# A change to a kernel

A Trainium2 kernel in raw Bass. Each change is traced through the code before it is run; then its result is given, and at the end why.

## The inputs

From the reference program:

~~~python
kernel_name = 'mk_perceiver_d2_seqx_r8_8d0760'
~~~

The reference program's inputs, by name, type and shape:

~~~text
x: float32 [32, 64, 256]
ctx_512: float32 [32, 1601, 64]
L0_xattn_Wq: float32 [256, 256]
L0_xattn_Wkv_expand: float32 [512, 64]
L0_xattn_Wout: float32 [256, 256]
L0_attn_Wq: float32 [256, 256]
L0_attn_bq: float32 [256]
L0_attn_Wk: float32 [256, 256]
L0_attn_bk: float32 [256]
L0_attn_Wv: float32 [256, 256]
L0_attn_bv: float32 [256]
L0_attn_Wo: float32 [256, 256]
L0_attn_bo: float32 [256]
L0_ffn_w1: float32 [1024, 256]
L0_ffn_w2: float32 [256, 1024]
L1_xattn_Wq: float32 [2048, 256]
L1_xattn_w_kc_q: float32 [16, 128, 192]
L1_xattn_w_kc_kv: float32 [16, 128, 64]
L1_xattn_W_qr: float32 [16, 192, 64]
L1_xattn_W_kr: float32 [16, 64, 64]
L1_xattn_Wo: float32 [256, 2048]
L1_attn_Wq: float32 [256, 256]
L1_attn_Wk: float32 [256, 256]
L1_attn_Wv: float32 [256, 256]
L1_attn_Wo: float32 [256, 256]
L1_ffn_gate_w: float32 [16, 256]
L1_ffn_sgate_w: float32 [1, 256]
L1_ffn_w13: float32 [16, 352, 256]
L1_ffn_w2: float32 [16, 256, 176]
L1_ffn_shared_gate_up_w: float32 [1408, 256]
L1_ffn_shared_down_w: float32 [256, 704]
~~~

## The kernel

This version passes the check below. Parts that the changes do not touch are left out, as marked.

~~~python
import math
from contextlib import ExitStack
import numpy as np
import concourse.bass as bass
from concourse import mybir
F32 = mybir.dt.float32
F32R = mybir.dt.float32r
BF16 = mybir.dt.bfloat16
ALU = mybir.AluOpType
ACT = mybir.ActivationFunctionType
AX = mybir.AxisListType
P = 128
B, S, D = 32, 64, 256
NT = B * S // P
DC = D // P
H, DH = 16, 16
# ... lines 17 to 20 left out
SK = 1601
DCX = 64
# ... lines 23 to 28 left out
        self.engine, self.sem, self.base, self.n = engine, sem, 0, 0
# ... lines 30 to 39 left out
def rounds(engine, first, order, start=lambda r: None):
# ... lines 41 to 53 left out
def small_attention(nc, sb, pb, sem, kind, name, w, x_all, const, nth, steps_before):
    ident, identb, maskb, head4, onesbd = (const[k] for k in ("ident", "identb", "maskb", "head4", "onesbd"))
    G = range(SLOTS)
    before = nth * NT
# ... lines 58 to 66 left out
    prob = [sb(f"{name}_prob{g}", [P, H, S]) for g in G]
    rmax = [sb(f"{name}_rmax{g}", [P, H]) for g in G]
    probT = [sb(f"{name}_probT{g}", [P, NP, P]) for g in G]
    rden = [sb(f"{name}_rden{g}", [P, D]) for g in G]
# ... lines 71 to 97 left out
    s_exp = sem("attention_exp")
# ... lines 99 to 103 left out
    s_x = sem("attention_x_updated")
# ... lines 105 to 111 left out
    def is_first(r):
        return isinstance(r, int) and r == 0
    with nc.Block() as block:
        @block.gpsimd
        def _(pool):
# ... lines 117 to 120 left out
            with pool.Fori(0, ROUNDS) as r:
# ... lines 122 to 131 left out
                if kind == "bias":
                    for g in G:
                        x = x_all[:, bass.ds(r * SLOTS + g, 1), :]
                        pool.wait_ge(s_xn, r * SLOTS + before + g + 1)
                        pool.tensor_tensor(x, x, added[:, :].unsqueeze(1), ALU.add).then_inc(s_xb, 1)
        @block.tensor
        def _(pe):
# ... lines 139 to 182 left out
            def scores(r, g):
                pe.wait_ge(s_x, LEAD + r * SLOTS + before)
# ... lines 185 to 189 left out
                for c in range(DC):
                    for u in range(2):
                        rows = slice(S * u, S * u + S)
                        for b in range(2):
                            last = pe.matmul(score[g][S * b:S * b + S, u, c * D:(c + 1) * D],
                                             qT[g][rows, c, b * S:(b + 1) * S], kbd[g][rows, c, :, b * S:(b + 1) * S],
                                             start=False, stop=(c == DC - 1), skip_group_check=True)
                last.then_inc(s_sc, 1)
            def turn_probs(r, g):
                pe.wait_ge(s_exp, r * SLOTS + before + g + 1)
                for j in range(NP):
                    last = pe.transpose(score[g][:, j // 4, (j % 4) * P:(j % 4 + 1) * P],
                                        prob[g][:, 2 * j:2 * j + 2, :], ident[:, :])
# ... lines 203 to 232 left out
        def _(act):
# ... lines 234 to 257 left out
            def exps(r, g):
                act.wait_ge(s_shift, r * SLOTS + before + g + 1)
                act.activation(prob[g][:, :, :], prob[g][:, :, :], ACT.Exp, scale=DH ** -0.5).then_inc(s_exp, 1)
# ... lines 261 to 267 left out
        def _(dve):
            step = Steps(dve, s_dve)
            if nth == 0:
                dve.sem_inc(s_x, LEAD)
            if kind == "bias":
                dve.wait_ge(s_bo, 1)
                dve.tensor_tensor(added[:, :], front[0][:, 0:D], w["bo"][:, :], ALU.add).then_inc(s_boc, 1)
            def normalise(r, slot):
                if slot:
# ... lines 277 to 281 left out
                for g in G:
                    dve.tensor_scalar(mv[g][:, 1:2], mv[g][:, 1:2], EPS, None, ALU.add).then_inc(s_var, 1)
# ... lines 284 to 287 left out
            def keep_qk(r, g):
# ... lines 289 to 291 left out
                if kind == "bias":
                    dve.tensor_tensor(qk[g][:, :], front[g][:, :], w["bqk"][:, :], ALU.add).then_inc(s_qkc, 1)
                else:
# ... lines 295 to 300 left out
                    dve.tensor_tensor(qk[g][:, :], t1[g][:, :], t2[g][:, :], ALU.add).then_inc(s_qkc, 1)
            def shift(r, g):
# ... lines 303 to 305 left out
                dve.tensor_tensor(prob[g][:, :, :], sc, rmax[g][:, :].unsqueeze(2).broadcast_to([P, H, S]),
                                  ALU.subtract).then_inc(s_shift, 1)
            def scale_heads(r, g):
                dve.wait_ge(s_o, r * SLOTS + before + g + 1)
                step.done(dve.reciprocal(rden[g][:, :], score[g][:, 0, D:2 * D]))
                dve.tensor_tensor(headsT[g][:, :, :], score[g][:, 0, 0:D].rearrange("p (c t) -> p c t", c=DC),
                                  rden[g][:, :].rearrange("p (c t) -> p c t", c=DC), ALU.mult).then_inc(s_on, 1)
            def update_x(r, g):
# ... lines 314 to 317 left out
                dve.tensor_tensor(x, score[g][:, 1, 0:D].unsqueeze(1), x, ALU.add).then_inc(s_x, 1)
# ... lines 319 to 326 left out
CP = CH // 2
QW = CP * S
SKP = 1608
KQ = SKP // 4
KC = 402
NKC = SKP // KC
NKT = -(-SK // P)
NSUM = NKT - 1
PIECES = 16
def context_weights(sb, prep_sb, a):
    kept = (sb("cx_wbig", [P, DC, CP, 2 * CQ]), sb("cx_mw", [P, CP, 2, 3, DCX]), sb("cx_wvo", [P, CP, D]))
    shapes = {"wq": [P, CH, D], "wkcq": [P, CH, CQ], "wqrT": [DCX, CH, 2, CQ], "wkrT": [DCX, CH, DCX],
              "wkckv": [P, CH, DCX], "woT": [P, CH, D]}
    raw = {key: prep_sb(f"cx_{key}", shape) for key, shape in shapes.items()}
    return kept, raw, [(raw[key][tuple(slice(None) for _ in shape)], a[f"cx_{key}"])
                       for key, shape in shapes.items()]
def absorb_weights(nc, sem, raw, wbig, mw, wvo):
    wq, wkcq, wqrT, wkrT, wkckv, woT = (raw[key] for key in ("wq", "wkcq", "wqrT", "wkrT", "wkckv", "woT"))
    with ExitStack() as prep:
        bank = [prep.enter_context(nc.psum_tensor(f"cx_prep{i}", [P, 512], F32)) for i in range(8)]
        s_made = sem("cx_prep_made")
        s_dve = sem("cx_prep_kept_dve")
        s_act = sem("cx_prep_kept_act")
        def big(pe, o, n):
            j, c = divmod(n, DC)
            for e in range(2):
                last = pe.matmul(o[:, e * CQ:(e + 1) * CQ], wq[:, 2 * j + e, c * P:(c + 1) * P],
                                 wkcq[:, 2 * j + e, :], start=True, stop=True)
            return last
        def rotated(pe, o, j):
            for cs in range(2):
                for e, tile, rows, cols in ((0, 0, slice(0, P), slice(0, P)), (0, 1, slice(0, 64), slice(P, CQ)),
                                            (1, 1, slice(64, P), slice(P, CQ)), (1, 2, slice(0, P), slice(0, P))):
                    at = (cs * 3 + tile) * DCX
                    last = pe.matmul(o[rows, at:at + DCX], wqrT[:, 2 * j + e, cs, cols], wkrT[:, 2 * j + e, :],
                                     start=True, stop=True)
            return last
        def values(pe, o, j):
            for e in range(2):
                last = pe.matmul(o[DCX * e:DCX * e + DCX, 0:D], wkckv[:, 2 * j + e, :], woT[:, 2 * j + e, :],
                                 start=True, stop=True)
            return last
        jobs = [(big, n, wbig[:, n % DC, n // DC, :], 2 * CQ) for n in range(CP * DC)]
        jobs += [(rotated, j, mw[:, j, :, :, :], 6 * DCX) for j in range(CP)]
        jobs += [(values, j, wvo[:, j, :], D) for j in range(CP)]
        with nc.Block() as block:
            @block.tensor
            def _(pe):
                for n, (product, j, _, _) in enumerate(jobs):
                    if n >= 8:
                        pe.wait_ge(s_act if n % 2 else s_dve, (n - 8) // 2 + 1)
                    product(pe, bank[n % 8], j).then_inc(s_made, 1)
            @block.vector
            def _(dve):
                for n, (_, _, kept, w) in enumerate(jobs):
                    if n % 2 == 0:
                        dve.wait_ge(s_made, n + 1)
                        dve.tensor_copy(kept, bank[n % 8][:, 0:w]).then_inc(s_dve, 1)
            @block.scalar
            def _(act):
                for n, (_, _, kept, w) in enumerate(jobs):
                    if n % 2 == 1:
                        act.wait_ge(s_made, n + 1)
                        act.copy(kept, bank[n % 8][:, 0:w]).then_inc(s_act, 1)
def context_attention(nc, sb, pb, sem, a, x_all, const, wbig, mw, wvo):
    ident = const["ident"]
    tab = sb("cx_tab", [P, 2, 3, S])
    kcos = sb("cx_kcos", [DCX, SKP])
    ksin = sb("cx_ksin", [DCX, SKP])
    ctx = sb("cx_ctx", [DCX, SKP])
    ctxr = sb("cx_ctxr", [DCX, SKP])
    kr = sb("cx_kr", [DCX, SKP])
    k1 = [sb(f"cx_k1{i}", [P, SKP], F32R) for i in range(2)]
    k2 = [sb(f"cx_k2{i}", [P, SKP], F32R) for i in range(2)]
    kv = [sb(f"cx_kv{i}", [P, NKT, DCX]) for i in range(2)]
    q1 = [sb(f"cx_q1{i}", [P, 2, CP, S], F32R) for i in range(2)]
    q2 = [sb(f"cx_q2{i}", [P, 2, CP, S], F32R) for i in range(2)]
    qs = sb("cx_qs", [DCX, 2, CP, S])
    stats = sb("cx_stats", [P, 6])
    mv = sb("cx_mv", [P, 3])
    rstd = sb("cx_rstd", [P, 1])
    xn = sb("cx_xn", [P, D])
    xnT = sb("cx_xnT", [P, DC, P])
# ... lines 410 to 423 stand in the diff
    st = [pb(f"cx_st{e}", [P, 512]) for e in range(2)]
    av = pb("cx_av", [P, 512])
    misc = pb("cx_misc", [P, 512])
    load(nc, sem("cx_loaded"), [(tab[:, :, :, :], a["cx_tab"]), (kcos[:, :], a["cx_kcos"]),
                                (ksin[:, :], a["cx_ksin"])])
    s_set = sem("cx_padding_set")
    s_one = sem("cx_ones_set")
    s_ctx = sem("cx_context_loaded")
    s_rope = sem("cx_context_turned")
    s_kr = sem("cx_keys_summed")
    s_k1 = sem("cx_kh_kept")
    s_k2 = sem("cx_k2_kept")
    s_kl = sem("cx_kl_kept")
    s_kt = sem("cx_keys_transposed")
    s_kv = sem("cx_kv_kept")
    s_var = sem("cx_variance")
    s_rstd = sem("cx_rstd_made")
    s_xn = sem("cx_normalised")
    s_xT = sem("cx_x_turned")
    s_xTc = sem("cx_xT_kept")
    s_big = sem("cx_big_queries")
    s_rot = sem("cx_queries_rotated")
    s_eff = sem("cx_queries_made")
    s_q1a = sem("cx_even_q1_kept")
    s_q2a = sem("cx_even_q2_kept")
    s_q1b = sem("cx_odd_q1_kept")
    s_q2b = sem("cx_odd_q2_kept")
    s_mx = sem("cx_max_scores")
    s_mr = sem("cx_max_reduced")
    s_nm = sem("cx_negated_max")
    s_row = sem("cx_max_row")
    s_rowk = sem("cx_max_row_kept")
# ... lines 456 to 462 stand in the diff
    s_hd = sem("cx_heads_scaled")
    s_out = sem("cx_out")
    s_x = sem("cx_x_updated")
    s_dve = sem("cx_dve_step")
    def nk(kt):
        return min(P, SK - kt * P)
    HEADS_AT = 2
    OUT_AT = 4
    TURN_AT = 6
    ROWS_AT = NKT - 3
    SUM_AT = (8, 9, 11, 12)
    def pieces(e, kt, third):
        start, end = 3 * (5 if e else 3), 3 * ROWS_AT
        first = lambda k: min(max(0, -(-(k - start) * PIECES // (end - start))), PIECES)
        return range(first(3 * kt + third), first(3 * kt + third + 1))
    def slot(kt):
        return kt % RING if kt < NKT - 1 else RING
    def batches(engine, before, batch):
        before()
        batch(0, 0, 0, True, True)
        with engine.Fori(0, NT - 2) as t:
            batch(2 * t + 1, t, 1, True, True)
            batch(2 * t + 2, t + 1, 0, True, True)
        batch(B - 3, NT - 2, 1, True, True)
        batch(B - 2, NT - 1, 0, False, True)
        batch(B - 1, NT - 1, 1, False, False)
    def is_first(n):
        return isinstance(n, int) and n == 0
    with nc.Block() as block:
        @block.sync
        def _(sp):
            def fetch(n):
                sp.dma_start(ctx[:, :], a["cx_ctxT"][bass.ds(n, 1), :, :]).then_inc(s_ctx, 16)
                sp.dma_start(ctxr[:, :], a["cx_ctxrT"][bass.ds(n, 1), :, :]).then_inc(s_ctx, 16)
            fetch(0)
            with sp.Fori(1, B) as n:
                sp.wait_ge(s_kr, n * NKC)
                fetch(n)
        @block.gpsimd
        def _(pool):
            def rotate(n, c):
                cols = slice(c * KC, (c + 1) * KC)
                if c == 0:
                    pool.wait_ge(s_ctx, 32 * n + 32)
                pool.tensor_tensor(ctx[:, cols], ctx[:, cols], kcos[:, cols], ALU.mult)
                pool.tensor_tensor(ctxr[:, cols], ctxr[:, cols], ksin[:, cols], ALU.mult).then_inc(s_rope, 1)
            def root(t):
                pool.wait_ge(s_var, t + 1)
# ... lines 511 to 524 stand in the diff
                    pool.memset(q2[i][DCX:P, :, :, :].bitcast(F32), 0.0).then_inc(s_set, 1)
                pool.wait_ge(s_set, 4)
                for i in range(2):
                    pool.memset(k2[i][DCX:DCX + 1, :].bitcast(F32), 1.0).then_inc(s_set, 1)
                pool.wait_ge(s_set, 6)
                root(0)
                for n in range(2):
                    for c in range(NKC):
                        rotate(n, c)
            def batch(n, t, e, more, next):
                for kt in range(1, NKT):
                    add(n, kt)
                    if more and kt % 2 == 1 and 3 <= kt < 3 + 2 * NKC:
                        rotate(n + 2, kt // 2 - 1)
                    if more and e == 0 and kt == ROWS_AT:
                        root(t + 1)
            batches(pool, before, batch)
        @block.tensor
        def _(pe):
            def turn_keys(n, q):
                pe.wait_ge(s_kr, (n + 1) * NKC)
                if q == 1:
                    pe.wait_ge(s_kv, 2 * n + 1)
                for kt in range(8 * q, min(8 * q + 8, NKT)):
                    o, keys = misc[0:nk(kt), (kt % 8) * DCX:(kt % 8 + 1) * DCX], kr[:, kt * P:kt * P + nk(kt)]
                    if kt == 8 * q:
                        pe.matmul(o, keys, ident[0:DCX, 0:DCX], start=True, stop=True)
                    else:
                        last = pe.transpose(o, keys, ident[0:DCX, 0:DCX])
                last.then_inc(s_kt, 1)
            def turn_x(t):
                pe.wait_ge(s_xn, t + 1)
                if not is_first(t):
                    pe.wait_ge(s_mr, 2 * t * PIECES)
                for c in range(DC):
                    last = pe.transpose(mx[0][:, 0, c * P:(c + 1) * P], xn[:, c * P:(c + 1) * P], ident[:, :])
                last.then_inc(s_xT, 1)
            def big(t, j):
                if j == 0:
                    pe.wait_ge(s_xTc, t + 1)
                if j >= 2:
                    pe.wait_ge(s_rot, t * CP + j - 1)
                for tile in range(3):
                    for c in range(DC):
                        last = pe.matmul(mx[j % 2][:, 0, tile * P:(tile + 1) * P],
                                         wbig[:, c, j, tile * P:(tile + 1) * P], xnT[:, c, :],
                                         start=(c == 0), stop=(c == DC - 1))
                last.then_inc(s_big, 1)
            def effective(t, j):
                pe.wait_ge(s_rot, t * CP + j + 1)
                at = (j % 4) * P
                for cs in range(2):
                    for i in range(2):
                        for e in range(2):
                            tile = (0, 2)[e] if i == 0 else 1
                            rows = slice(0, P) if i == 0 else slice(64 * e, 64 * e + 64)
                            last = pe.matmul(mx[j // 4][DCX * e:DCX * e + DCX, 1, at:at + P],
                                             mw[rows, j, cs, tile, :], turn[j % 2][rows, cs, tile, :, :],
                                             start=(cs == 0 and i == 0), stop=(cs == 1 and i == 1))
                last.then_inc(s_eff, 1)
            def queries(t, j):
                if 2 <= j < CP + 2:
                    effective(t, j - 2)
                if j < CP:
                    big(t, j)
            def max_scores(t, n, e, i):
                b = i % 2
                if i == 0:
                    pe.wait_ge(s_kl, n + 1)
                    pe.wait_ge(s_k2, n + 1)
                    if e == 0:
                        pe.wait_ge(s_q1a, 2 * t + 2)
                        pe.wait_ge(s_q2a, 2 * t + 2)
                    else:
                        pe.wait_ge(s_q1b, t + 1)
                        pe.wait_ge(s_q2b, t + 1)
                if not (is_first(n) and i < 2):
                    pe.wait_ge(s_mr, n * PIECES + max(i - 1, 0))
                q = q1[e][:, :, :, :].rearrange("p e j s -> p (e j s)")[:, (i // 2) * P:(i // 2 + 1) * P]
                for h in range(2):
                    lo = (2 * b + h) * KQ
                    last = pe.matmul(mx[b][:, h, 0:KQ], q, k1[e][:, lo:lo + KQ], start=True, stop=True)
                last.then_inc(s_mx, 1)
            def max_rows(n, p):
                if p == 0:
                    pe.wait_ge(s_nm, n + 1)
                    pe.wait_ge(s_kv, 2 * n + 2)
                else:
                    pe.wait_ge(s_rowk, 2 * n + 1)
                for i in range(4):
                    for part, (w, lo) in enumerate(((nmh, True), (nml, False))):
                        last = pe.matmul(misc[0:1, i * P:(i + 1) * P], w[:, 4 * p + i:4 * p + i + 1], identb[:, :],
                                         start=(part == 0), stop=(part == 1))
                last.then_inc(s_row, 1)
            def scores(n, e, kt, p):
                keys = slice(kt * P, kt * P + nk(kt))
                g = 2 * kt + p
                if not (is_first(n) and g < 2):
                    pe.wait_ge(s_exp, n * 2 * NKT + g - 1)
                if g == 0:
                    pe.wait_ge(s_rowk, 2 * n + 2)
                pe.matmul(st[p][0:nk(kt), :], k1[e][:, keys], q1[e][:, p, :, :], start=True, stop=False)
                pe.matmul(st[p][0:nk(kt), :], k2[e][:, keys], q2[e][:, p, :, :], start=False, stop=True)\
                    .then_inc(s_st, 1)
            def values(n, e, kt):
                pe.wait_ge(s_exp, n * 2 * NKT + 2 * kt + 2)
                if kt == 0:
                    pe.wait_ge(s_kv, 2 * n + 2)
                    if not is_first(n):
                        pe.wait_ge(s_avk, n)
                for p in range(2):
                    last = pe.matmul(av[DCX * p:DCX * p + DCX, :], kv[e][0:nk(kt), kt, :],
# ... lines 637 to 647 stand in the diff
                for j in range(CP):
                    last = pe.matmul(misc[:, 0:D], heads[:, j, :, :], wvo[:, j, :],
                                     start=(j == 0), stop=(j == CP - 1))
                last.then_inc(s_out, 1)
            def before():
                pe.wait_ge(s_set, 6)
                pe.wait_ge(s_one, 1)
                turn_keys(0, 0)
                turn_keys(0, 1)
                turn_x(0)
                for j in range(CP + 2):
                    queries(0, j)
                for i in range(PIECES):
                    max_scores(0, 0, 0, i)
                max_rows(0, 0)
                max_rows(0, 1)
                scores(0, 0, 0, 0)
                scores(0, 0, 0, 1)
            def batch(n, t, e, more, next):
                for kt in range(NKT):
                    if kt == 0 and more and e == 1:
                        turn_x(t + 1)
                    for third in range(3):
                        if third == 2:
                            values(n, e, kt)
                        elif kt + 1 < NKT:
                            scores(n, e, kt + 1, third)
                        elif next:
                            scores(n + 1, 1 - e, 0, third)
                        if more and e == 1 and third < 2 and kt <= CP // 2:
                            queries(t + 1, 2 * kt + third)
                        if next:
                            for i in pieces(e, kt, third):
                                max_scores(t + e, n + 1, 1 - e, i)
                    if kt == 0 and not is_first(n):
                        denominators(n - 1)
                    if kt == OUT_AT and e == 0 and not is_first(n):
                        out(t - 1)
                    if kt in (TURN_AT, TURN_AT + 1) and next:
                        if kt == TURN_AT and not is_first(n):
                            if e == 0:
                                pe.wait_ge(s_x, t)
                            else:
                                pe.wait_ge(s_hd, n)
                        turn_keys(n + 1, kt - TURN_AT)
                    if kt in (ROWS_AT, ROWS_AT + 1) and next:
                        max_rows(n + 1, kt - ROWS_AT)
            batches(pe, before, batch)
            denominators(B - 1)
            out(NT - 1)
        @block.scalar
        def _(act):
            def keep_keys(n, e, k, s_k):
                act.wait_ge(s_kr, (n + 1) * NKC)
                if not isinstance(n, int) or n >= 2:
                    act.wait_ge(s_st, (n - 1) * 2 * NKT)
                act.copy(k[e][0:DCX, :], kr[:, :]).then_inc(s_k, 1)
            def keep_kv(n, e, q):
                act.wait_ge(s_kt, 2 * n + q + 1)
                if q == 0:
                    if not isinstance(n, int) or n >= 2:
                        act.wait_ge(s_av, (n - 1) * NKT)
                    act.copy(kv[e][:, 0:8, :], misc[:, :]).then_inc(s_kv, 1)
                else:
                    m = nk(NKT - 1)
                    act.copy(kv[e][:, 8:NKT - 1, :], misc[:, 0:(NKT - 9) * DCX])
                    act.copy(kv[e][0:m, NKT - 1, :], misc[0:m, (NKT - 9) * DCX:(NKT - 8) * DCX]).then_inc(s_kv, 1)
            def keep_x(t):
                act.wait_ge(s_xT, t + 1)
                act.copy(xnT[:, :, :], mx[0][:, 0, 0:D]).then_inc(s_xTc, 1)
            def keep_queries(t, g):
                act.wait_ge(s_eff, t * CP + 4 * g + 4)
                if g == 0 and not is_first(t):
                    act.wait_ge(s_st, (2 * t - 1) * 2 * NKT)
                    act.wait_ge(s_q2b, t)
                for e in range(2):
                    q = mx[g][DCX * e:DCX * e + DCX, 1, :].rearrange("p (j b s) -> p j b s", b=2, s=S)
                    for up in range(2):
                        act.copy(q1[0][DCX * up:DCX * up + DCX, e, 4 * g:4 * g + 4, :], q[:, :, 0, :])
                    last = act.copy(qs[:, e, 4 * g:4 * g + 4, :], q[:, :, 1, :])
                last.then_inc(s_q1a, 1)
            def odd_queries(t):
                if not is_first(t):
                    act.wait_ge(s_st, 2 * t * 2 * NKT)
                for up in range(2):
                    last = act.copy(q1[1][DCX * up:DCX * up + DCX, :, :, :], qs[:, :, :, :])
                last.then_inc(s_q1b, 1)
            def exps(n, kt):
                rows = slice(0, nk(kt))
                for p in range(2):
                    act.wait_ge(s_st, n * 2 * NKT + 2 * kt + p + 1)
                    if p == 0 and not (is_first(n) and (kt < RING or kt == NKT - 1)):
                        if kt == NKT - 1:
                            use, m = n - 1, NKT - 1
                        elif kt < RING:
                            use, m = n - 1, NKT - 1 - RING + kt
# ... lines 744 to 751 stand in the diff
                act.copy(q2[e][DCX:DCX + 1, p, :, :], misc[0:1, :]).then_inc(s_rowk, 1)
            def keep_summed(n):
                act.wait_ge(s_av, (n + 1) * NKT)
                if not is_first(n):
                    act.wait_ge(s_hd, n)
                act.copy(summed[:, :, :], av[:, :]).then_inc(s_avk, 1)
            def before():
                act.wait_ge(s_set, 6)
                keep_keys(0, 0, k1, s_k1)
                keep_keys(0, 0, k2, s_k2)
                keep_kv(0, 0, 0)
                keep_kv(0, 0, 1)
                keep_x(0)
                for g in range(2):
                    keep_queries(0, g)
                keep_rows(0, 0, 0)
                keep_rows(0, 0, 1)
            def batch(n, t, e, more, next):
                for kt in range(NKT):
                    exps(n, kt)
                    if kt == 0 and not is_first(n):
                        keep_summed(n - 1)
                    if kt == 0 and more and e == 1:
                        keep_x(t + 1)
                    if kt == 0 and e == 0:
                        odd_queries(t)
                    if kt == 0 and next:
                        keep_keys(n + 1, 1 - e, k1, s_k1)
                    if kt == 1 and next:
                        keep_keys(n + 1, 1 - e, k2, s_k2)
                    if kt in (3, 4) and more and e == 1:
                        keep_queries(t + 1, kt - 3)
                    if kt in (TURN_AT + 1, TURN_AT + 2) and next:
                        keep_kv(n + 1, 1 - e, kt - TURN_AT - 1)
                    if kt in (ROWS_AT + 1, ROWS_AT + 2) and next:
                        keep_rows(n + 1, 1 - e, kt - ROWS_AT - 1)
            batches(act, before, batch)
            keep_summed(B - 1)
        @block.vector
        def _(dve):
            step = Steps(dve, s_dve)
            def sum_keys(n, c):
                cols = slice(c * KC, (c + 1) * KC)
                dve.wait_ge(s_rope, n * NKC + c + 1)
                if c == 0 and not is_first(n):
                    dve.wait_ge(s_k2, n)
                    dve.wait_ge(s_kt, 2 * n)
                    dve.wait_ge(s_kl, n)
                dve.tensor_tensor(kr[:, cols], ctx[:, cols], ctxr[:, cols], ALU.add).then_inc(s_kr, 1)
            def keep_kl(n, e):
                dve.wait_ge(s_k1, n + 1)
                dve.wait_ge(s_kr, (n + 1) * NKC)
                dve.tensor_tensor(k1[e][DCX:P, :], kr[:, :], k1[e][0:DCX, :].bitcast(F32), ALU.subtract)\
                    .then_inc(s_kl, 1)
            def normalise(t, base):
                step.start(base)
                x = x_all[:, bass.ds(t, 1), :]
                step.done(dve.bn_stats(stats[:, :], x))
                dve.memset(mv[:, 2:3], 0.0)
                step.done(dve.bn_aggr(mv[:, 0:2], stats[:, :]))
                dve.tensor_scalar(mv[:, 1:2], mv[:, 1:2], EPS, None, ALU.add).then_inc(s_var, 1)
                dve.wait_ge(s_rstd, t + 1)
                if not is_first(t):
                    dve.wait_ge(s_xT, t)
                dve.tensor_scalar(xn[:, :], x, mv[:, 0:1], rstd[:, 0:1], ALU.subtract, ALU.mult).then_inc(s_xn, 1)
            def rotate(t, j):
                dve.wait_ge(s_big, t * CP + j + 1)
                if j >= 2:
                    dve.wait_ge(s_eff, t * CP + j - 1)
                q = mx[j % 2][:, 0, 0:3 * P].rearrange("p (m b s) -> p m b s", b=2, s=S)
                for cs in range(2):
                    last = dve.tensor_tensor(turn[j % 2][:, cs, :, :, :], q,
                                             tab[:, cs, :, :].unsqueeze(2).broadcast_to([P, 3, 2, S]), ALU.mult)
                last.then_inc(s_rot, 1)
            def split(t, g):
                dve.wait_ge(s_q1a, 2 * t + g + 1)
                for e in range(2):
                    q = mx[g][DCX * e:DCX * e + DCX, 1, :].rearrange("p (j b s) -> p j b s", b=2, s=S)
                    last = dve.tensor_tensor(q2[0][0:DCX, e, 4 * g:4 * g + 4, :], q[:, :, 0, :],
                                             q1[0][0:DCX, e, 4 * g:4 * g + 4, :].bitcast(F32), ALU.subtract)
                last.then_inc(s_q2a, 1)
            def odd_queries(t):
                dve.wait_ge(s_q1b, t + 1)
                dve.tensor_tensor(q2[1][0:DCX, :, :, :], qs[:, :, :, :], q1[1][0:DCX, :, :, :].bitcast(F32),
                                  ALU.subtract).then_inc(s_q2b, 1)
            def reduce_max(n, i):
                dve.wait_ge(s_mx, n * PIECES + i + 1)
                dve.tensor_reduce(mhalf[:, i // 2, i % 2:i % 2 + 1], mx[i % 2][:, :, 0:KQ], AX.XY, ALU.max)\
                    .then_inc(s_mr, 1)
            def negate_max(n, base):
                step.start(base)
                dve.wait_ge(s_mr, (n + 1) * PIECES)
# ... lines 844 to 867 stand in the diff
                x = x_all[:, bass.ds(t, 1), :]
                dve.tensor_tensor(x, misc[:, 0:D].unsqueeze(1), x, ALU.add).then_inc(s_x, 1)
            def before():
                dve.memset(ones[:, :], 1.0)
                dve.tensor_copy(identb[:, :], ident[:, :]).then_inc(s_one, 1)
                normalise(0, 0)
                for c in range(NKC):
                    sum_keys(0, c)
                keep_kl(0, 0)
                for j in range(CP):
                    rotate(0, j)
                    if j == 5:
                        split(0, 0)
                split(0, 1)
                for c in range(NKC):
                    sum_keys(1, c)
                for i in range(PIECES):
                    reduce_max(0, i)
                negate_max(0, 2)
            def batch(n, t, e, more, next):
# ... lines 888 to 895 stand in the diff
                            for i in pieces(e, kt, third):
                                reduce_max(n + 1, i)
                    if kt == 0 and e == 0:
                        odd_queries(t)
                    if kt == 1 and next:
                        keep_kl(n + 1, 1 - e)
                    if kt in (HEADS_AT, HEADS_AT + 1) and not is_first(n):
                        invert(n - 1, kt - HEADS_AT)
                        if kt == HEADS_AT + 1:
                            scale_heads(n - 1, 1 - e)
                    if kt in (3, 4) and more and e == 1:
                        split(t + 1, kt - 3)
                    if kt == OUT_AT + 1 and e == 0 and not is_first(n):
                        update_x(t - 1)
                    if more and kt in SUM_AT:
                        sum_keys(n + 2, SUM_AT.index(kt))
                    if more and e == 0 and kt == ROWS_AT:
                        normalise(t + 1, base + (2 if next else 0))
                    if next and kt == ROWS_AT - 1:
                        negate_max(n + 1, base)
            batches(dve, before, batch)
            invert(B - 1, 0)
            invert(B - 1, 1)
            scale_heads(B - 1, 1)
            update_x(NT - 1)
def context_layout(inp, a, rows, spread):
    f = np.float32
    a["cx_wq"] = inp["L1_xattn_Wq"].reshape(CH, CK, D).transpose(1, 0, 2)
    odd = np.concatenate([np.arange(P, CQ), np.arange(P)])
    wkcq = inp["L1_xattn_w_kc_q"].transpose(1, 0, 2)
    a["cx_wkcq"] = np.stack([wkcq[:, 0::2], wkcq[:, 1::2][:, :, odd]], axis=2).reshape(CK, CH, CQ)
    wqr = inp["L1_xattn_W_qr"]
    a["cx_wqrT"] = np.stack([wqr, np.roll(wqr, HALF, axis=1)], axis=1).transpose(3, 0, 1, 2)
    a["cx_wkrT"] = inp["L1_xattn_W_kr"].transpose(2, 0, 1)
    a["cx_wkckv"] = inp["L1_xattn_w_kc_kv"].transpose(1, 0, 2)
    a["cx_woT"] = inp["L1_xattn_Wo"].reshape(D, CH, CK).transpose(2, 1, 0)
    def angles(n, dim):
        inv = f(1.0) / f(10000.0) ** (np.arange(0, dim, 2, dtype=f) / f(dim))
        g = np.arange(n, dtype=f)[:, None] * inv[None, :].astype(f)
        return np.repeat(np.cos(g), 2, axis=1).astype(f), np.repeat(np.sin(g), 2, axis=1).astype(f)
    cos, sin = angles(S, CQ)
    sin = np.roll(sin, HALF, axis=1) * np.where(np.arange(CQ) < HALF, 1.0, -1.0).astype(f)
    tab = np.stack([cos.T, sin.T], axis=0)
    lo, hi = tab[:, 0:P], tab[:, P:CQ]
    a["cx_tab"] = np.stack([lo, np.concatenate([hi, hi], axis=1), lo], axis=2).transpose(1, 0, 2, 3)
    cos, sin = angles(SK, DCX)
    sin = sin * np.where(np.arange(DCX) < DCX // 2, -1.0, 1.0).astype(f)
    at = np.minimum(np.arange(SKP), SK - 1)
    a["cx_kcos"], a["cx_ksin"] = cos[at].T, sin[at].T
    ctxT = inp["ctx_512"][:, at, :].transpose(0, 2, 1)
    a["cx_ctxT"] = ctxT
    a["cx_ctxrT"] = np.roll(ctxT, DCX // 2, axis=1)
def quantise_rows(dve, step, rows, q_out, amax, inv, back, tmp, signal):
    step.each(lambda g: dve.tensor_reduce(amax[g], rows[g], AX.X, ALU.max, apply_absolute_value=True))
    step.each(lambda g: dve.tensor_scalar(amax[g], amax[g], 1e-5, None, ALU.max))
    for g in range(SLOTS):
        dve.tensor_scalar(back[g], amax[g], 1.0 / 127.0, None, ALU.mult)
    step.each(lambda g: dve.reciprocal(inv[g], amax[g]))
    step.each(lambda g: dve.tensor_scalar(inv[g], inv[g], 127.0, None, ALU.mult))
    step.each(lambda g: dve.tensor_scalar(tmp[g], rows[g], inv[g], ROUND, ALU.mult, ALU.add))
    step.each(lambda g: dve.tensor_scalar(tmp[g], tmp[g], ROUND, 127.0, ALU.subtract, ALU.min))
    for g in range(SLOTS):
        dve.tensor_scalar(q_out[g], tmp[g], -128.0, None, ALU.max).then_inc(signal, 1)
def quantised_mlp(nc, sb, pb, sem, a, x_all, const, sem_later, later):
    ident = const["ident"]
    name = "f0"
    G = range(SLOTS)
    FC = FF // P
    w1T = sb("f0_w1T", [P, DC, FF], BF16)
    w2T = sb("f0_w2T", [P, FC, D], BF16)
    s1row = sb("f0_s1row", [P, FF])
    s2row = sb("f0_s2row", [P, D])
    identb = sb("f0_identb", [P, P], BF16)
    with ExitStack() as prep:
        def psb(nm, shape, dt=F32):
            return prep.enter_context(nc.sbuf_tensor(nm, shape, dt))
        def ppb(nm, shape, dt=F32):
            return prep.enter_context(nc.psum_tensor(nm, shape, dt))
        w1 = psb("f0_w1", [P, FC, D])
        w2 = psb("f0_w2", [P, DC, FF])
# ... lines 976 to 980 left out
        ones = psb("f0_ones", [P, P])
# ... lines 982 to 989 left out
        with nc.Block() as block:
            @block.vector
            def _(dve):
                step = Steps(dve, s_step)
                dve.memset(ones[:, :], 1.0)
                dve.tensor_copy(identb[:, :], ident[:, :])
                for w, q, lo, n, width in ((w1, q1, 0, FC, D), (w2, q2, FC, DC, FF)):
                    sc, rc = asum[:, lo:lo + n], rec[:, lo:lo + n]
                    step.done(dve.tensor_reduce(sc, w[:, :, :], AX.X, ALU.add, apply_absolute_value=True))
                    step.done(dve.tensor_scalar(sc, sc, 1.0 / width, 1e-5, ALU.mult, ALU.max))
                    step.done(dve.reciprocal(rc, sc))
                    step.done(dve.tensor_tensor(w[:, :, :], w[:, :, :], rc.unsqueeze(2).broadcast_to([P, n, width]),
                                                ALU.mult))
                    step.done(dve.tensor_scalar(w[:, :, :], w[:, :, :], ROUND, ROUND, ALU.add, ALU.subtract))
# ... lines 1004 to 1014 left out
            def _(pe):
# ... lines 1016 to 1020 left out
                for i in range(FC):
                    pe.matmul(s1ps[:, i * P:(i + 1) * P], ones[:, :], diag[:, i, :], start=True, stop=True)
                for i in range(DC):
                    last = pe.matmul(s2ps[:, i * P:(i + 1) * P], ones[:, :], diag[:, FC + i, :], start=True, stop=True)
# ... lines 1025 to 1053 left out
    s_x = sem("f0_x_updated")
    s_dve = sem("f0_dve_step")
    steps_ahead, dve_steps = 9, 16
    with nc.Block() as block:
# ... lines 1058 to 1065 left out
        def _(pe):
# ... lines 1067 to 1071 left out
            def up_product(r, g):
                pe.wait_ge(s_y1Tc, r * SLOTS + g + 1)
                if not (isinstance(r, int) and r == 0):
# ... lines 1075 to 1085 left out
            def down_product(r, g):
                pe.wait_ge(s_y2Tc, r * SLOTS + g + 1)
                if not (isinstance(r, int) and r == 0):
                    pe.wait_ge(s_x, r * SLOTS)
# ... lines 1090 to 1106 left out
        def _(dve):
            step = Steps(dve, s_dve)
            def normalise(r, slot):
                if slot:
# ... lines 1111 to 1115 left out
                for g in G:
                    dve.tensor_scalar(mv[g][:, 1:2], mv[g][:, 1:2], EPS, None, ALU.add).then_inc(s_var, 1)
# ... lines 1118 to 1127 left out
            def quantise_hidden(r, slot):
                if slot:
# ... lines 1130 to 1134 left out
            def update_x(r, g):
# ... lines 1136 to 1141 left out
                for g in G:
                    x = x_all[:, bass.ds(r * SLOTS + g, 1), :]
                    dve.tensor_tensor(x, tmp[g][:, 0:D].unsqueeze(1), x, ALU.add).then_inc(s_x, 1)
# ... lines 1145 to 1155 left out
    before = sb("moe_before", [P, E, E])
# ... lines 1157 to 1160 left out
def experts_mlp(nc, sb, pb, sem, x_all, const, wgu, wd, wr, before):
# ... lines 1162 to 1176 left out
    RING = 3
# ... lines 1178 to 1183 left out
    acc = pb("moe_acc", [P, 512])
# ... lines 1185 to 1201 left out
    s_acc = sem("moe_down")
    s_x = sem("moe_x_updated")
# ... lines 1204 to 1211 left out
    with nc.Block() as block:
# ... lines 1213 to 1224 left out
        def _(pe):
# ... lines 1226 to 1257 left out
            def down(t, q):
                pe.wait_ge(s_turnc, LEAD + t * NQ + q + 1)
                if q == 0:
                    pe.wait_ge(s_x, LEAD + t)
                for k in range(4 * q, 4 * q + 4):
                    n = min(P, NF - k * P)
                    last = pe.matmul(acc[:, 0:D], hidT[q % 2][0:n, k % 4, :], wd[0:n, k, :],
                                     start=(k == 0), stop=(k == NFC - 1))
                if q == NQ - 1:
                    last.then_inc(s_acc, 1)
# ... lines 1268 to 1320 left out
        def _(dve):
            step = Steps(dve, s_dve)
            dve.sem_inc(s_hid, LEAD)
            dve.sem_inc(s_x, LEAD)
            def normalise(t, g):
# ... lines 1326 to 1329 left out
                dve.tensor_scalar(mv[g][:, 1:2], mv[g][:, 1:2], EPS, None, ALU.add).then_inc(s_var, 1)
# ... lines 1331 to 1337 left out
            def coefficients(t, g):
                dve.wait_ge(s_rx, t + 1)
                dve.tensor_scalar(rw[g][:, E:E + 1], rw[g][:, E:E + 1], 1.0, None, ALU.add)
                step.done(dve.reciprocal(rsum[g][:, :], rsum[g][:, :]))
                dve.reciprocal(coef[g][:, E:E + 1], rw[g][:, E:E + 1])
# ... lines 1343 to 1348 left out
                step.done(dve.tensor_tensor(ahead[g][:, :, :], ahead[g][:, :, :], equal[g][:, :, :], ALU.add))
                step.done(dve.tensor_reduce(rank[g][:, :], ahead[g][:, :, :], AX.X, ALU.add))
# ... lines 1351 to 1361 left out
            def update_x(t):
                dve.wait_ge(s_acc, t + 1)
                x = x_all[:, bass.ds(t, 1), :]
                dve.tensor_tensor(x, acc[:, 0:D].unsqueeze(1), x, ALU.add).then_inc(s_x, 1)
# ... lines 1366 to 1380 left out
def more_layout(inp, a, rows, spread):
    context_layout(inp, a, rows, spread)
# ... lines 1383 to 1385 left out
    a["moe_wr"] = rows(np.concatenate([inp["L1_ffn_gate_w"], inp["L1_ffn_sgate_w"]], axis=0))
# ... lines 1387 to 1412 left out
def attention_weights(sb, a, phase, kind):
# ... lines 1414 to 1423 left out
    return w, [(w[key][tuple(slice(None) for _ in shape)], a[f"{phase}_{key}"]) for key, shape in shapes.items()]
# ... lines 1425 to 1427 left out
        def sem(name):
            if name not in semaphores:
                semaphores[name] = whole.enter_context(nc.semaphore(name))
            return semaphores[name]
        def holder(stack):
            def sb(name, shape, dt=F32):
                return stack.enter_context(nc.sbuf_tensor(name, shape, dt))
# ... lines 1435 to 1437 left out
        sb, _ = holder(whole)
# ... lines 1439 to 1492 left out
def _layout(inp):
    f = np.float32
    def rows(m):
# ... lines 1496 to 1511 left out
    a["a0_q"] = rows(inp["L0_xattn_Wq"])
# ... lines 1513 to 1515 left out
    a["a0_o"] = rows(inp["L0_xattn_Wout"])
    for ph, src in (("a1", "L0_attn"), ("a2", "L1_attn")):
        a[f"{ph}_qk"] = np.concatenate([rows(inp[f"{src}_Wq"]), rows(inp[f"{src}_Wk"])], axis=2)
        a[f"{ph}_v"] = halves(rows(inp[f"{src}_Wv"]))
        a[f"{ph}_o"] = rows(inp[f"{src}_Wo"])
# ... lines 1521 to 1528 left out
    more_layout(inp, a, rows, spread)
# ... lines 1530 to 1541 left out
~~~

## The check

Each version is built for the chip and then run in the instruction-level simulator with its race detector on. The run must end, and the outputs must be finite and agree with the reference within bounds. A version can fail by a data race, a semaphore race, a deadlock, NaN or inf, wrong values, a read of memory that it has not written, or a refusal by the build. The simulator fills memory that was never written with NaN and refuses most reads of bytes that still belong to an earlier tile.

## Change 1, to the kernel above

~~~diff
--- before.py
+++ after.py
@@ -410,14 +410,13 @@
     turn = [sb(f"cx_turn{i}", [P, 2, 3, 2, S]) for i in range(2)]
     RING = 3
     prob = [sb(f"cx_prob{i}", [P, 2, QW]) for i in range(RING + 1)]
-    acc = [sb(f"cx_acc{e}", [P, QW]) for e in range(2)]
+    acc = sb("cx_acc", [P, 2, QW])
     ones = sb("cx_ones", [P, DCX])
     identb = sb("cx_identb", [P, P], BF16)
     mhalf = sb("cx_mhalf", [P, PIECES // 2, 2])
     nmax = sb("cx_nmax", [P, PIECES // 2])
     nmh = sb("cx_nmh", [P, PIECES // 2], BF16)
     nml = sb("cx_nml", [P, PIECES // 2], BF16)
-    rden = sb("cx_rden", [P, QW])
     summed = sb("cx_summed", [P, CP, S])
     heads = sb("cx_heads", [P, CP, 2, S])
     mx = [pb(f"cx_mx{i}", [P, 2, 512]) for i in range(2)]
@@ -456,7 +455,7 @@
     s_st = sem("cx_scores")
     s_exp = sem("cx_exp")
     s_av = sem("cx_values_added")
-    s_acc = [sem("cx_even_sum"), sem("cx_odd_sum")]
+    s_acc = sem("cx_exp_sum")
     s_sum = sem("cx_denominators")
     s_rcp = sem("cx_reciprocals")
     s_avk = sem("cx_summed_kept")
@@ -511,14 +510,13 @@
                 pool.tensor_tensor(rstd[:, :], mv[:, 1:2], const["minus_half"][:, 0:1], ALU.pow).then_inc(s_rstd, 1)
             def add(n, kt):
                 rows = slice(0, nk(kt))
-                pool.wait_ge(s_exp, n * 2 * NKT + 2 * kt + 1)
+                pool.wait_ge(s_exp, n * 2 * NKT + 2 * kt + 2)
                 if kt == 1:
                     pool.wait_ge(s_sum, n)
                 else:
-                    pool.wait_ge(s_acc[0], n * NSUM + kt - 1)
-                sofar = prob[0][rows, 0, :] if kt == 1 else acc[0][rows, :]
-                pool.tensor_tensor(acc[0][rows, :], sofar, prob[slot(kt)][rows, 0, :], ALU.add)\
-                    .then_inc(s_acc[0], 1)
+                    pool.wait_ge(s_acc, n * NSUM + kt - 1)
+                sofar = prob[0][rows, :, :] if kt == 1 else acc[rows, :, :]
+                pool.tensor_tensor(acc[rows, :, :], sofar, prob[slot(kt)][rows, :, :], ALU.add).then_inc(s_acc, 1)
             def before():
                 for i in range(2):
                     pool.memset(k2[i][DCX:P, :].bitcast(F32), 0.0).then_inc(s_set, 1)
@@ -637,11 +635,12 @@
                                      prob[slot(kt)][0:nk(kt), p, :], start=(kt == 0), stop=(kt == NKT - 1))
                 last.then_inc(s_av, 1)
             def denominators(n):
-                for p in range(2):
-                    pe.wait_ge(s_acc[p], (n + 1) * NSUM)
+                pe.wait_ge(s_acc, (n + 1) * NSUM)
+                if isinstance(n, int) and n > 0:
+                    pe.wait_ge(*((s_hd, n) if n % 2 else (s_x, n // 2)))
                 pe.wait_ge(s_rowk, min(2 * n + 4, 2 * B) if isinstance(n, int) else 2 * n + 4)
                 for p in range(2):
-                    last = pe.matmul(misc[DCX * p:DCX * p + DCX, :], ones[:, :], acc[p][:, :], start=True, stop=True)
+                    last = pe.matmul(misc[DCX * p:DCX * p + DCX, :], ones[:, :], acc[:, p, :], start=True, stop=True)
                 last.then_inc(s_sum, 1)
             def out(t):
                 pe.wait_ge(s_hd, 2 * t + 2)
@@ -744,8 +743,7 @@
                         else:
                             use, m = n, kt - RING
                         act.wait_ge(s_av, use * NKT + m + 1)
-                        for s in s_acc:
-                            act.wait_ge(s, use * NSUM + max(m, 1))
+                        act.wait_ge(s_acc, use * NSUM + max(m, 1))
                     act.activation(prob[slot(kt)][rows, p, :], st[p][rows, :], ACT.Exp).then_inc(s_exp, 1)
             def keep_rows(n, e, p):
                 act.wait_ge(s_row, 2 * n + p + 1)
@@ -844,24 +842,14 @@
                 step.done(dve.tensor_reduce(nmax[:, :], mhalf[:, :, :], AX.X, ALU.max, negate=True))
                 step.done(dve.tensor_copy(nmh[:, :], nmax[:, :]))
                 dve.tensor_tensor(nml[:, :], nmax[:, :], nmh[:, :], ALU.subtract).then_inc(s_nm, 1)
-            def add(n, kt):
-                rows = slice(0, nk(kt))
-                dve.wait_ge(s_exp, n * 2 * NKT + 2 * kt + 2)
-                if kt == 1:
-                    dve.wait_ge(s_sum, n)
-                else:
-                    dve.wait_ge(s_acc[1], n * NSUM + kt - 1)
-                sofar = prob[0][rows, 1, :] if kt == 1 else acc[1][rows, :]
-                dve.tensor_tensor(acc[1][rows, :], sofar, prob[slot(kt)][rows, 1, :], ALU.add)\
-                    .then_inc(s_acc[1], 1)
             def invert(n, half):
                 dve.wait_ge(s_sum, n + 1)
                 cols = slice(half * QW // 2, (half + 1) * QW // 2)
-                dve.reciprocal(rden[:, cols], misc[:, cols]).then_inc(s_rcp, 1)
+                dve.reciprocal(misc[:, cols], misc[:, cols]).then_inc(s_rcp, 1)
             def scale_heads(n, e):
                 dve.wait_ge(s_rcp, 2 * n + 2)
                 dve.wait_ge(s_avk, n + 1)
-                dve.tensor_tensor(heads[:, :, e, :], summed[:, :, :], rden[:, :].rearrange("p (j s) -> p j s", s=S),
+                dve.tensor_tensor(heads[:, :, e, :], summed[:, :, :], misc[:, :].rearrange("p (j s) -> p j s", s=S),
                                   ALU.mult).then_inc(s_hd, 1)
             def update_x(t):
                 dve.wait_ge(s_out, t + 1)
@@ -888,8 +876,6 @@
                 base = 4 + 6 * t + (4 if e else 0)
                 for kt in range(NKT):
                     for third in range(3):
-                        if third == 1 and kt:
-                            add(n, kt)
                         if third < 2 and more and e == 1 and kt < CP // 2:
                             rotate(t + 1, 2 * kt + third)
                         if next:
~~~

### Trace

1. The diff in order.
 - `acc` goes from two [P, QW] SBUF tiles to one [P, 2, QW] tile, and `rden` goes away.
 - `s_acc` goes from a list of two semaphores to one.
 - The pool `add` waits for `2 * kt + 2` and adds both halves of `prob` into `acc`.
 - `denominators` waits on the single `s_acc`, gains a wait on `s_hd` or `s_x` for Python-int n > 0, and reads `acc[:, p, :]`.
 - `exps` waits on the single `s_acc`.
 - The vector `add` and its call are removed; `invert` writes its reciprocal back into `misc`; `scale_heads` reads `misc`.

2. Sizes. NKT = ceil(1601/128) = 13, NSUM = 12, nk(12) = 65. Queries are kept as two groups of four, so CP = 8 and QW = 8·64 = 512; `misc` is one [P, 512] bank. SBUF use falls by one QW row. `prob[i]` is [P, 2, QW], so `acc[rows, :, :]`, `sofar` and `prob[slot(kt)][rows, :, :]` agree in shape. All are in SBUF, legal for GpSimd.

3. Does the pool add read finished exponentials? `exps` increments `s_exp` once per p, so after (n, kt, 1) the count is n·26 + 2kt + 2, exactly the new wait. For n = 0: kt = 1 waits 4, kt = 7 waits 16, kt = 12 waits 26. At kt = 1 all 128 rows of both halves are written from `prob[0]` and `prob[1]`, so the 65-row trip at kt = 12 finds the rest filled, and the denominator matmul over all P rows reads written bytes. Successive adds are ordered by `s_acc, n * NSUM + kt - 1`. Batch n's first add waits `s_sum` ≥ n, after the matmul of batch n−1 has read `acc`. This closes.

4. Can `exps` overwrite a `prob` slot still being summed? Add m is increment use·12 + m, and `prob[0]` is read by the kt = 1 add, hence `max(m, 1)`. At kt = 3 the wait is n·12 + 1; at kt = 0 of batch n, m = 9 gives (n−1)·12 + 9, the last user of slot 0; at kt = 12, m = 12. One increment now covers both halves, and `s_av` covers the values matmul.

5. Does `misc` stay untouched between `denominators(n-1)` and `scale_heads(n-1)`? In batch n, PE writes it at kt = 0; DVE inverts at kt 2 and 3, and scales at kt 3. The next PE writer for even n = 2t is `out(t-1)`, which waits `s_hd, 2 * t`; `scale_heads(2t-1)` is the 2t-th increment. `turn_keys` at kt = 6 then waits `s_x, t`, after `update_x(t-1)` read the bank. For odd n there is no `out`, and `turn_keys` waits `s_hd, n`, the increment of `scale_heads(n-1)`. Both routes are guarded.

6. The reverse edge: can `denominators` overwrite bytes in use? Inside the loop its predecessor on `misc` is `max_rows(n, 1)`, whose reader is `keep_rows`; `s_rowk` ≥ 2(n−1)+4 = 2n+2 covers that. Symbolic n gets no new wait, but step 5's waits precede it on PE in batch n−1. The exception is the tail. Batch 31 has next = False and e = 1, so no `out`, no `turn_keys` and no `max_rows` come between `denominators(30)` and `denominators(31)`. There n = 31 is an int and odd, giving `s_hd` ≥ 31, which `scale_heads(30)` supplies. That is the hole the new line fills.

7. Can the new wait hang? Int calls are n = 28, 29, 30 and 31. `denominators(28)` needs `s_x` ≥ 14: `update_x(13)`, DVE batch 28, kt = 5. `denominators(29)` needs `s_hd` ≥ 29: `scale_heads(28)`, DVE batch 29, kt = 3, while the call is in PE batch 30. `denominators(30)` needs `s_x` ≥ 15, from `update_x(14)` in batch 30. All come from an earlier batch. The last, `s_hd` ≥ 31, comes from DVE batch 31 at kt = 3, fed by `denominators(30)` at kt = 0. No cycle.

8. Operands. The in-place reciprocal is fp32 PSUM to PSUM. The Trainium skill's PSUM page lets VectorE read PSUM and write it with 4-byte dtypes. `scale_heads` has one PSUM tensor (`misc`) and one SBUF tensor (`summed`), within the limit of one PSUM input. The 2×_2P split that endangers overlap needs SBUF on both sides, and here input and output coincide. `scale_heads` waits `s_rcp` ≥ 2n+2, both halves, so the same-engine read-after-write is covered by a semaphore. VectorE writes leave the written bits alone, but `denominators`, `out` and `max_rows` open with start=True and `turn_keys` opens with a start=True matmul, so no stale value is accumulated.

9. The removed vector `add` took DVE waits on `s_exp`, `s_sum` and `s_acc[1]`. Does remaining DVE work depend on them?
 - `sum_keys` has `s_k2`, `s_kt`, `s_kl` and `s_rope`.
 - `keep_kl` overwrites `k1`'s upper half, read by the scores two batches back; it waits `s_k1`, raised after ACT waited for `s_st`.
 - `split` and `odd_queries` inherit the same from `s_q1a` and `s_q1b`.
 - `negate_max` overwrites `nmh` and `nml`, read by `max_rows(n)` in batch n−1; it waits `s_mr`, fed by `s_mx` from later PE matmuls, and that page says matmuls complete in program order.
 - `scale_heads` overwrites `heads` after `update_x` waited `s_out`.
 None leaned on the lost waits.

10. Does the pool's larger role form a cycle? At kt = 10, `root(t + 1)` waits `s_var` from DVE `normalise`. By then DVE has finished the sixteen maxima (`pieces` ends at 30 = 3·10). DVE's `sum_keys` at kt 8 and 9 needs pool rotations from kt 3 and 5. Pool's `rotate(n + 2, 0)` needs a fetch gated by `sum_keys(n + 1)`, done a batch earlier. DVE `invert` at kt = 2 needs `s_sum`, which needs pool adds of batch n−1 only. Progress is acyclic. `step` bases count only `normalise` and `negate_max`, as the removed `add` never used `step`.

11. Forecast: no fault emerged. The riskiest new access is the prolonged use of `misc` by `invert` and `scale_heads`; it closes by the `s_hd`/`s_x` waits in `out` and `turn_keys`, and at the tail by `pe.wait_ge(*((s_hd, n) if n % 2 else (s_x, n // 2)))`. The version should pass.

Verdict before the run: it passes the check (chance of passing: 90 in 100).

### Result

The version passed the check. It also gave the right result on a Trainium2 chip.

## Why change 1 passed

A near version failed with a data race:

~~~text
PsumBankConflict: PSUM bank conflict (core 0): PE WRITE(cx_misc) and the earlier DVE READ(cx_misc) both use PSUM bank 7, partitions 0-31, and nothing orders them: the earlier instruction is DVE instruction #2037 and engine PE is only synchronized with DVE instructions through #2034.
Prior Instruction I-6102 : DVE TensorTensor wait:S[cx_summed_kept]>=31 out=[dt.float32@cx_heads_set:[[1024, 128], [128, 8], [1, 64]]] in=[dt.float32@cx_summed_set:[[512, 128], [1, 512]], dt.float32@cx_misc_set:[[512, 128], [1, 512]]] op=AluOpType.mult  update:S[cx_heads_scaled]++1
[cut]
~~~

From that version to this one:

~~~diff
--- before.py
+++ after.py
@@ -637,4 +637,6 @@
             def denominators(n):
                 pe.wait_ge(s_acc, (n + 1) * NSUM)
+                if isinstance(n, int) and n > 0:
+                    pe.wait_ge(*((s_hd, n) if n % 2 else (s_x, n // 2)))
                 pe.wait_ge(s_rowk, min(2 * n + 4, 2 * B) if isinstance(n, int) else 2 * n + 4)
                 for p in range(2):
~~~

The change makes `misc` live longer. `scale_heads` now reads it directly, where the old code copied the reciprocals to `rden`. The weakest place is the tail. `batch(B - 1, NT - 1, 1, False, False)` has e = 1 and `next` False, so between `denominators(30)` and `denominators(31)` PE runs no `out` and no `turn_keys`, whose waits on `s_hd` or `s_x` guard the bank in other batches. For n = 31 the line `pe.wait_ge(*((s_hd, n) if n % 2 else (s_x, n // 2)))` waits for `s_hd` ≥ 31, the increment of `scale_heads(30)`.

The near version lacks only that line and its `if`. Its message names a PE write to `cx_misc` against a DVE multiply that waits `cx_summed_kept` ≥ 31. That is n + 1 with n = 30, so `scale_heads(30)`; the PE write is likely the matmul of `denominators(31)`.

In the old kernel PE waited on `s_acc[1]`. DVE's batch-31 adds raised it, and those after kt = 3 follow `invert(30)` and `scale_heads(30)` in DVE code. Moving the sum to the pool removed that order. The deciding rule, from the PSUM skill page and the message, is that two engines on one bank and quadrant must be ordered.

The trace in hindsight. Steps 5 and 6 decided it: they followed each PE writer of `misc` and found the tail as the one gap, filled by `s_hd` ≥ 31. Step 9 looked only at the waits DVE lost and left out the order PE lost with `s_acc[1]`, but step 6 covers the place that needed it. The simulator pass settles the doubts about a cycle in steps 7 and 10 and about build legality in step 8; the chip run agrees with the in-place reciprocal. No chip run of the near version is shown. CP = 8 in step 2 rests on the grouping of queries, since the definition of `CH` is left out; the verdict does not depend on it.

To carry over. When a copy out of PSUM is dropped and work moves to another engine, list every later PE writer of that bank, the peeled last trips included, and find for each a wait that covers the bank's new last reader.
